# A change to a kernel

A Trainium2 kernel in raw Bass. Each change is traced through the code before it is run; then its result is given, and at the end why.

## The inputs

The reference program's inputs, by name, type and shape:

~~~text
L0_attn_x: float32 [1, 2048, 128]
L0_attn_Wq: float32 [128, 1024]
L0_attn_bq: float32 [1024]
L0_attn_Wk: float32 [128, 1024]
L0_attn_bk: float32 [1024]
L0_attn_Wv: float32 [128, 1024]
L0_attn_bv: float32 [1024]
L0_attn_Wo: float32 [1024, 128]
L0_attn_bo: float32 [128]
L0_ffn_ln1_w: float32 [128]
L0_ffn_ln2_w: float32 [128]
L0_ffn_Wq: float32 [128, 128]
L0_ffn_bq: float32 [128]
L0_ffn_Wk: float32 [128, 32]
L0_ffn_bk: float32 [32]
L0_ffn_Wv: float32 [128, 32]
L0_ffn_bv: float32 [32]
L0_ffn_qn_w: float32 [8]
L0_ffn_kn_w: float32 [8]
L0_ffn_Wg: float32 [8, 8]
L0_ffn_bg: float32 [8]
L0_ffn_Wo: float32 [128, 128]
L0_ffn_bo: float32 [128]
L0_ffn_Wr: float32 [128, 8]
L0_ffn_br: float32 [8]
L0_ffn_W1: float32 [8, 128, 512]
L0_ffn_b1: float32 [8, 512]
L0_ffn_W2: float32 [8, 256, 128]
L0_ffn_b2: float32 [8, 128]
L1_attn_norm_w: float32 [128]
L1_attn_in_proj_w: float32 [772, 128]
L1_attn_conv_w: float32 [256, 4]
L1_attn_conv_b: float32 [256]
L1_attn_A_log: float32 [4]
L1_attn_D: float32 [4]
L1_attn_dt_bias: float32 [4]
L1_attn_out_proj_w: float32 [128, 256]
L1_ffn_w1_w: float32 [512, 128]
L1_ffn_w1_s: float32 [512]
L1_ffn_w2_w: float32 [512, 128]
L1_ffn_w2_s: float32 [512]
L1_ffn_h1_w: float32 [512, 512]
L1_ffn_h1_s: float32 [512]
L1_ffn_h2_w: float32 [512, 512]
L1_ffn_h2_s: float32 [512]
L1_ffn_w3_w: float32 [128, 512]
L1_ffn_w3_s: float32 [128]
~~~

## The kernel

This version passes the check below. Parts that the changes do not touch are left out, as marked.

~~~python
from contextlib import ExitStack
import numpy as np
import concourse.bass as bass
import concourse.mybir as mybir
F32 = mybir.dt.float32
F32R = mybir.dt.float32r
I32, U32 = mybir.dt.int32, mybir.dt.uint32
BF16 = mybir.dt.bfloat16
ALU = mybir.AluOpType
ACT = mybir.ActivationFunctionType
X_AXIS = mybir.AxisListType.X
P = 128
T = 2048
D = 128
NT = T // P
TB = 512
NB = T // TB
TPB = TB // P
# ... lines 19 to 27 left out
DI, NH, PD = 256, 4, 64
KW = 4
MI = DI // P
FH = 512
FO = FH // P
# ... lines 33 to 42 left out
SBUFS, PBUFS = 3, 6
# ... lines 44 to 48 left out
    def mark(self, instruction):
        instruction.then_inc(self.sem, 1)
        self.n += 1
        return self.n
    def settle(self):
        self.eng.wait_ge(self.sem, self.n)
    def alone(self, instruction):
        self.mark(instruction)
        self.settle()
def over(ap, n):
    return ap.unsqueeze(len(ap.shape)).broadcast_to(list(ap.shape) + [n])
def product(pe, dst, w, x, start, stop):
    (wh, wl), (xh, xl) = w, x
    pe.matmul(dst, wh, xh, start=start, stop=False)
    pe.matmul(dst, wh, xl, start=False, stop=False)
    return pe.matmul(dst, wl, xh, start=False, stop=stop)
def along(ap, n):
    return ap.unsqueeze(1).broadcast_to([ap.shape[0], n] + list(ap.shape[1:]))
def build(nc, io, out):
    ctx = ExitStack()
    with ctx:
        def sb(name, cols, dt=F32, rows=P):
            return ctx.enter_context(nc.sbuf_tensor(name, [rows, cols], dt))
        def sem(name):
            return ctx.enter_context(nc.semaphore(name))
        res = sb("res", NT * D)[:, :].rearrange("p (i d) -> p i d", i=NT)
# ... lines 75 to 78 left out
        with ExitStack() as first_names:
            xn, xnT, row, r1, r2, r3 = (first_names.enter_context(nc.sbuf_tensor(name, [P, cols], F32))
# ... lines 81 to 93 left out
        w3s_bc = small[:, 384:512]
# ... lines 95 to 106 left out
        convw = row[:, 284:292].rearrange("p (m k) -> p m k", m=MI)
# ... lines 108 to 119 left out
        qkv = r2[:, 16384:17920].rearrange("p (b i c) -> p b i c", b=2, i=TPB)
        rot = r2[:, 17920:18560].rearrange("p (i h d) -> p i h d", i=TPB, d=QD)
        rot_a = r2[:, 18560:18880].rearrange("p (i d h) -> p i d h", i=TPB, d=4)
        rot_b = r2[:, 18880:19200].rearrange("p (i d h) -> p i d h", i=TPB, d=4)
        sq_first = r1[:, 0:640].rearrange("p (i d h) -> p i d h", i=TPB, d=QD)
        sq = r2[:, 18560:19200].rearrange("p (i d h) -> p i d h", i=TPB, d=QD)
# ... lines 126 to 144 left out
        kvb = r2[:, 20224:20480].rearrange("p (j c) -> p j c", j=HC)
# ... lines 146 to 169 left out
        homes = ((r1, 12352, 5), (r1, 13120, 7), (r2, 8192, TPB))
        h2_rows = [a[:, at + HOME * i:at + HOME * i + DT] for a, at, n in homes for i in range(n)]
        h2 = [a[:, 0:D] for a in h2_rows]
        token_columns = [a[:, at:at + HOME * n].rearrange("p (i c) -> p i c", i=n)[:, :, D]
                         for a, at, n in homes]
        w1f, w2f = r2[:, 16384:20480], xnT
# ... lines 176 to 205 left out
        ysb = r3[:, 0:SLOTS * D].rearrange("p (t d) -> p t d", t=SLOTS)
# ... lines 207 to 217 left out
        hs_ = r2[:, 10240:10240 + SLOTS * DT].rearrange("p (t d) -> p t d", t=SLOTS)
        xsh, xsl = r1r[:, 8192:8192 + SLOTS * D], r1r[:, 11136:11136 + SLOTS * D]
        athf = r2[:, 13312:13824].rearrange("p (b f) -> p b f", b=2)
        xsf = r1[:, 8192:8192 + AHEAD * D]
        inp = r2[:, 0:772]
        owT = r2[:, 772:1028].rearrange("p (m d) -> p m d", m=MI)
        f1 = r2[:, 1028:1540]
        f2 = r2[:, 1540:2052]
        fh1 = r2[:, 2052:4100].rearrange("p (k o) -> p k o", k=FO)
        fh2 = r2[:, 4100:6148].rearrange("p (k o) -> p k o", k=FO)
        f3 = r2[:, 6148:6660].rearrange("p (k d) -> p k d", k=FO)
        f12f, f12hf, f12lf = r2[:, 1028:2052], r2r[:, 18500:19524], r2r[:, 1028:2052]
# ... lines 230 to 234 left out
        fal = r2r[:, 6660:8708].rearrange("p (k t) -> p k t", k=FO)
        fbh = r2r[:, 14336:16384].rearrange("p (k t) -> p k t", k=FO)
        fbl = r2r[:, 8708:10756].rearrange("p (k t) -> p k t", k=FO)
        xnTh, xnTl = xnr[:, :], r2r[:, 12292:14340]
        FSPLIT = [(f12f, f12hf, f12lf)] + [(fh2[:, k, :], fh2h[k], fh2l[:, k, :]) for k in range(FO)] + [(fh1, fh1h, fh1l)]
# ... lines 240 to 246 stand in the diff
        cdiag = r2[:, 14336:15360].rearrange("p (m k j) -> p m k j", m=MI, k=KW)
        ctap = r3[:, 7024:8048].rearrange("p (m k j) -> p m k j", m=MI, k=KW)
        ctaph, ctapl = (r2r[:, 14336 + a:15360 + a].rearrange("p (m k j) -> p m k j", m=MI, k=KW) for a in (0, 1024))
        inh = r3r[:, 9216:9732]
        wzh, wCh, wBh, wBdh = inh[:, 0:256], inh[:, 256:384], inh[:, 384:512], inh[:, 384:516]
# ... lines 252 to 255 left out
        btd = r2[:, 16388:18500].rearrange("p (i c) -> p i c", i=NT)
        z2 = r1[:, 0:4096].rearrange("p (m t) -> p m t", m=MI)
        xc = r1[:, 8200:12296].rearrange("p (m t) -> p m t", m=MI)
# ... lines 259 to 266 left out
        thc = r3[:, c0 + 256:c0 + 1280].rearrange("p (m t) -> p m t", m=MI)
        fc = [r3[:, k0 + 512:k0 + 1024], r3[:, k0 + 1024:k0 + 1536], xnT[:, 1024:1536], xnT[:, 1536:2048]]
# ... lines 269 to 277 left out
        ed = r3[:, c0 + 256:c0 + 1280].rearrange("p (b h t) -> p b h t", b=2, h=NH)
        ec = r3[:, c0 + 1280:c0 + 2304].rearrange("p (b h t) -> p b h t", b=2, h=NH)
        mm = r3[:, c0 + 2304:c0 + 3328].rearrange("p (b h t) -> p b h t", b=2, h=NH)
        cs = r3[:, c0 + 3328:c0 + 4352].rearrange("p (b h t) -> p b h t", b=2, h=NH)
        dtx = r3[:, c0 + 4352:c0 + 4864].rearrange("p (b h d) -> p b h d", b=2, h=NH)
        dtw = r3[:, c0 + 4864:c0 + 5376].rearrange("p (b h d) -> p b h d", b=2, h=NH)
        hst = r3[:, c0 + 5376:c0 + 5632].rearrange("p (h d) -> p h d", h=NH)
        yg = r3[:, c0 + 5632:c0 + 6144].rearrange("p (b m t) -> p b m t", b=2, m=MI)
        ps = ctx.enter_context(nc.psum_tensor("ps", [P, 8, 512], F32))
        vw_rows = nc.dram_tensor("summary_value_rows", (HEADS * NC, D), F32, kind="Internal").ap()
        hbuf = nc.dram_tensor("rows_by_expert", (ROWS, DT), F32, kind="Internal").ap()
        bias_dram = nc.dram_tensor("bias_parts", (3, 5 * E, P), BF16, kind="Internal").ap()
        tbuf = nc.dram_tensor("rows_by_token", (1 + T + SLOTS * P, D), F32, kind="Internal").ap()
# ... lines 291 to 400 left out
        s_ce = sem("chunk_exponentials")
        s_cm = sem("chunk_operands_from_pool")
        s_cx = sem("chunk_operands_from_dve")
        s_cy = sem("chunk_outputs")
        s_cg = sem("chunk_gated")
        s_ch = sem("chunk_state_ready")
        s_co = sem("chunk_projected")
        s_ca = sem("chunk_added")
# ... lines 409 to 417 left out
        s_f4 = sem("ffn_down_products")
        s_fr = sem("ffn_scaled")
# ... lines 420 to 426 left out
        s_fin = sem("result_ready")
        s_zth = sem("z_tanh")
        s_xc = sem("convolution_silu")
        s_cst = sem("chunk_state_products")
        s_out = sem("result_stored")
# ... lines 432 to 507 left out
        PROJ = ([("XS", 0)] + early(0) + [("XS", 1)] + late(0)[:2] + early(1) + [("XS", 2)] + late(0)[2:3] + early(2)
                + [("XS", 3)] + late(0)[3:] + early(3) + [("T", 0)] + late(1) + [("T", 1)] + late(2) + late(3)
                + [("T", 2), ("T", 3), ("A", 0)])
# ... lines 511 to 526 left out
        NCH = NT
        FFN_PE = [("UP", 0, o) for o in range(FO)]
        for b in range(NB):
# ... lines 530 to 532 left out
            FFN_PE += [("DOWN", b, 0)]
# ... lines 534 to 541 left out
        def ffn_bank(what, b, o, part=0):
            return FFN_BANKS[what, b, o][part][0]
# ... lines 544 to 547 left out
        res_flat = res.rearrange("p i d -> p (i d)")
# ... lines 549 to 552 left out
        def _(sp):
            def block_loaded(q):
                sp.dma_start(res[:, 4 * q:4 * q + 4, :],
# ... lines 556 to 571 left out
            for dst, name in ((bq0, "a_bq"), (bk0, "a_bk"), (bv0, "a_bv")):
                sp.dma_start(dst, io[name]).then_inc(s_w0, 16)
            sp.dma_start(cmask, io["cmask"]).then_inc(s_w0, 16)
            sp.dma_start(bo0_bc, io["a_bo"].broadcast_to([P, D])).then_inc(s_w0, 16)
# ... lines 576 to 578 left out
            for dst, name in ((wo, "f_Wo"), (wr, "f_Wr"), (ln2, "f_ln2"), (bgc, "f_bgc")):
                sp.dma_start(dst, io[name]).then_inc(s_wrest, 16)
            for dst, name, n in ((bo_bc, "f_bo", D), (br_bc, "f_br", E), (rank, "rank", E)):
                sp.dma_start(dst, io[name].broadcast_to([P, n])).then_inc(s_wrest, 16)
            sp.dma_start(row[:, 284:292], io["s_convw"]).then_inc(s_convw, 16)
            def spread_keys(b, groups=range(NKV)):
                sp.wait_ge(s_kc, b + 1)
                for g in groups:
                    for j in range(REP):
                        sp.dma_start(kst[32 * j:32 * j + 32, g, b * TB:b * TB + TB].bitcast(F32),
# ... lines 589 to 607 left out
            def blanked(pieces):
                for c in pieces:
                    sp.wait_ge(s_exp, 2 * BLANK_AT[c])
                    sp.dma_start(hbuf[TB * c:TB * c + TB, :].rearrange("(p r) d -> p (r d)", p=P), zeros
# ... lines 612 to 640 left out
            for dst, name in ((inp, "s_inT"), (f1, "g_w1T"), (f2, "g_w2T"),
                              (normw, "s_norm"), (convb, "s_convb"), (d2, "s_D"),
                              (w1s, "g_w1s"), (w2s, "g_w2s"), (h1s, "g_h1s"), (h2s, "g_h2s")):
                sp.dma_start(dst, io[name]).then_inc(s_l1w, 16)
            sp.dma_start(owT, io["s_outT"].rearrange("(m p) d -> p m d", p=P)).then_inc(s_l1w, 16)
            for dst, name in ((fh1, "g_h1T"), (fh2, "g_h2T"), (f3, "g_w3T")):
                sp.dma_start(dst, io[name].rearrange("(k p) o -> p k o", p=P)).then_inc(s_l1w, 16)
            for dst, name, n in ((dtb, "s_dtb", NH), (alog, "s_Alog", NH), (w3s_bc, "g_w3s", D)):
                sp.dma_start(dst, io[name].broadcast_to([P, n])).then_inc(s_l1w, 16)
# ... lines 650 to 652 left out
            for t in range(AHEAD, SLOTS):
                r = ahead[t - AHEAD] if t < AHEAD + 2 * GROUP else first_row(t)
                sp.dma_start(hs_[:, t, :], hbuf[bass.ds(r, P), :]).then_inc(s_hs[(t - AHEAD) // GROUP], 16)
            sp.wait_ge(s_ysc, 16 * SLOTS)
            for q in range(NB):
                sp.dma_start(tg[:, TPB * q:TPB * q + TPB, :],
# ... lines 659 to 667 stand in the diff
            pool.memset(wg, 0.0).then_inc(s_pad, 1)
            pool.wait_ge(s_pad, 1)
            step.alone(pool.memset(vp[:, :, :, :], 0.0))
            for g in range(NKV):
                at = (QD + 1) * (g % 2) + QD
                step.mark(pool.memset(vp[:, :, g, at:at + 1], 1.0))
                step.settle()
            pool.sem_inc(s_vp, 1)
            pool.wait_ge(s_const, 16)
            at = slice(0, 32)
            step.alone(pool.tensor_copy(selk[at].rearrange("p (j y) -> p j y", j=REP), along(ident[at, at], REP)))
            pool.sem_inc(s_sel, 1)
# ... lines 680 to 686 left out
            for k in DIAG:
# ... lines 688 to 694 left out
                for n in (2 * k, 2 * k + 1):
                    pool.wait_ge(s_exp, n + 1)
                    blk = probs[:, n % PBUFS, :, off:off + P]
                    pool.affine_select(blk, blk, [[0, 2], [1, P]], ALU.is_ge, nothing, base=0,
# ... lines 699 to 708 left out
            for i in range(NT - TPB, NT):
                rows_scattered(i)
                pool.sem_inc(s_pace, 1)
# ... lines 712 to 716 left out
            pool.memset(hst, 0.0).then_inc(s_ch, 1)
            for b in range(NB):
                pool.wait_ge(s_xn2, TPB * (b + 1))
                blk = slice(TPB * b, TPB * b + TPB)
                pool.tensor_tensor(res[:, blk, :], res[:, blk, :], xn[:, blk, :], ALU.add).then_inc(s_xnd, 1)
# ... lines 722 to 725 left out
            for i in range(NCH):
                b = i % 2
                if i >= 2:
                    pool.wait_ge(s_cy, i - 1)
                pool.wait_ge(s_ce, 2 * i + 1)
# ... lines 731 to 736 stand in the diff
        def _(act):
            step = Steps(act, s_a)
            def block_roots(b):
                at = slice(TPB * b, TPB * b + TPB)
                act.wait_ge(s_var, 2 * b + 1)
# ... lines 742 to 744 left out
            def features_copied(b):
                act.wait_ge(s_xnT, b + 1)
                act.activation(xnT[:, b * TB:b * TB + TB], ps[:, b, :], ACT.Copy).then_inc(s_xnTc, 1)
# ... lines 748 to 767 left out
            act.activation(kst[:, 0, 0:TB], ps[:, 1, :], ACT.Copy).then_inc(s_skc, 1)
# ... lines 769 to 790 left out
            def first_rows_copied(t):
                act.wait_ge(s_dn, t + 1)
                at = P * (t % 2)
                act.activation(ysb[:, t, :], ps[:, 6, at:at + D], ACT.Copy).then_inc(s_yev, 1)
            for k in range(LAST_STEP + 1):
                for n in (2 * k, 2 * k + 1):
# ... lines 797 to 803 left out
                    act.activation(probs[:, n % PBUFS, :, off:TB], ps[:, b:b + 2, off:TB], ACT.Exp
                                   ).then_inc(s_exp, 1)
                if k in SUMM_EXP:
                    u = SUMM_EXP[k]
                    act.wait_ge(s_sub, u + 1)
                    blk = sc[:, u % 2, :, 0:summ_chunks(summ_tile(u)[0])]
                    act.activation(blk, blk, ACT.Exp).then_inc(s_ex, 1)
# ... lines 811 to 844 left out
            for step_ in range(AHEAD, SLOTS + 2):
# ... lines 846 to 850 left out
                if step_ >= AHEAD + 2:
                    t = step_ - 2
                    act.wait_ge(s_dn, t + 1)
                    act.activation(ysb[:, t, :], ps[:, 6 + t % 2, 0:D], ACT.Copy).then_inc(s_yev, 1)
# ... lines 855 to 873 left out
            def xs_high(b):
                act.wait_ge(s_pj, proj_done("XS", b))
                act.activation(xsTh[:, PAD + b * TB:PAD + b * TB + TB], ps[:, proj_bank("XS", b), :], ACT.Copy
                               ).then_inc(s_xsTh, 1)
            def tokens_read(b):
                for k in range(2):
                    act.wait_ge(s_pj, proj_done(f"D{k}", b))
                    act.activation(btd[:, TPB * b + 2 * k:TPB * b + 2 * k + 2, :],
                                   ps[:, proj_bank(f"D{k}", b), 0:264].rearrange("p (i c) -> p i c", c=132), ACT.Copy
                                   ).then_inc(s_pja, 1)
            def states_read(b):
                for what, dst in (("C", CT), ("B", BT)):
# ... lines 886 to 905 left out
            def xn_high(b):
                act.wait_ge(s_pj, proj_done("T", b))
# ... lines 908 to 955 left out
            def last_gelu(b, o):
                act.wait_ge(s_f3, FO * b + o + 1)
                if b:
                    act.wait_ge(s_f4, b)
                act.activation(fc[o], ps[:, ffn_bank("MID2", b, o), :], ACT.Gelu, scale=h2s[:, o:o + 1]
                               ).then_inc(s_fg3, 1)
            def decays(i):
                b = i % 2
                act.wait_ge(s_cd, NH * (i + 1))
                act.activation(ed[:, b], ed[:, b], ACT.Exp).then_inc(s_ce, 1)
                act.wait_ge(s_c1, i + 1)
                if i >= 2:
                    act.wait_ge(s_cm, 2 * (i - 1))
                    act.wait_ge(s_ch, i)
                act.activation(ec[:, b], ps[:, 1, :].rearrange("p (h t) -> p h t", h=NH), ACT.Exp).then_inc(s_ce, 1)
# ... lines 971 to 992 left out
        def _(pe):
# ... lines 994 to 1038 left out
            def first_up(t):
                e = expert_of[t] = pe.value_load(expert_i[0:1, t:t + 1], min_val=0, max_val=E - 1)
                dst = ps[:, 2 + t % 2, :]
# ... lines 1042 to 1056 left out
            def first_down(t):
                e = expert_of[t]
                dst = ps[:, 6, P * (t % 2):P * (t % 2) + D]
# ... lines 1060 to 1266 left out
            for step_ in range(AHEAD, SLOTS + 2):
                if step_ < SLOTS:
# ... lines 1269 to 1271 left out
                    dst = ps[:, 2 + t % 2, :]
# ... lines 1273 to 1275 left out
                    pe.matmul(dst, pick[0:STACK, t:t + 1].broadcast_to([STACK, P]), biases[:, 0:2 * HID],
                              start=True, stop=False)
                    pe.matmul(dst, xsh[:, x], w1h[:, cols_], start=False, stop=False)
                    pe.matmul(dst, xsh[:, x], w1l[:, cols_], start=False, stop=False)
                    pe.matmul(dst, xsl[:, x], w1h[:, cols_], start=False, stop=True).then_inc(s_up, 1)
# ... lines 1281 to 1283 left out
                if step_ >= AHEAD + 2:
                    t = step_ - 2
                    e = expert_of[t]
                    dst = ps[:, 6 + t % 2, 0:D]
                    pe.wait_ge(s_amh, t + 1)
                    pe.wait_ge(s_yev, t - 1)
                    pe.matmul(dst, pick[0:STACK, t:t + 1].broadcast_to([STACK, P]), biases[:, 2 * HID:],
                              start=True, stop=False)
                    for c in range(FC):
                        m = pe.matmul(dst, athf[:, t % 2, P * c:P * c + P], w2f[:, bass.ds(e * (FC * D) + c * D, D)],
                                      start=False, stop=(c == FC - 1))
                    m.then_inc(s_dn, 1)
                if AHEAD + 1 <= step_ <= SLOTS:
# ... lines 1297 to 1300 left out
                    else:
                        pe.wait_ge(s_amh, AHEAD)
                        pe.wait_ge(s_tap, MI)
# ... lines 1304 to 1313 left out
            pe.wait_ge(s_tap, MI + 2)
            pe.wait_ge(s_flo, FO + 3)
            def bank_free(unit):
                for bank, before in FFN_BANKS[unit]:
                    if before is None:
                        continue
# ... lines 1320 to 1326 left out
                    else:
                        pe.wait_ge(s_fr, b + 1)
            def up(b, o):
                bank_free(("UP", b, o))
                x = (xnTh[:, b * TB:b * TB + TB], xnTl[:, b * TB:b * TB + TB])
                for i in range(2):
                    cols_ = slice(FH * i + P * o, FH * i + P * o + P)
                    m = product(pe, ps[:, ffn_bank("UP", b, o, i), :], (f12hf[:, cols_], f12lf[:, cols_]), x,
                                start=True, stop=True)
                m.then_inc(s_fu, 1)
            for what, b in PROJ:
                if (what, b) == ("T", 2):
                    pe.wait_ge(s_fs, 1)
                    pe.wait_ge(s_z2, 2 * NB)
                    pe.wait_ge(s_pjv, dve_read("T", 0))
# ... lines 1342 to 1354 left out
                x = (xsTh[:, PAD + b * TB:PAD + b * TB + TB], xsTl[:, PAD + b * TB:PAD + b * TB + TB])
# ... lines 1356 to 1375 left out
                elif what in ("c0", "c1"):
                    m_ = int(what[1])
                    for k in range(KW):
                        at = slice(b * TB + k, b * TB + k + TB)
                        m = product(pe, ps[:, bank, :], (ctaph[:, m_, k, :], ctapl[:, m_, k, :]),
                                    (xsTh[:, at], xsTl[:, at]), start=(k == 0), stop=(k == KW - 1))
                    m.then_inc(s_pj, 1)
                elif what == "T":
# ... lines 1384 to 1387 left out
                else:
                    pe.wait_ge(s_av, 1)
                    pe.matmul(ps[:, bank, 0:NT * NH], tri, av.rearrange("p i h -> p (i h)"), start=True, stop=True)
                    pe.matmul(ps[:, bank, P:2 * P], av2.rearrange("p r i h -> p (r i h)"), tri, start=True, stop=True
                              ).then_inc(s_pj, 1)
            def middle(b, o):
# ... lines 1394 to 1397 left out
                for k in range(FO):
                    pe.wait_ge(s_fal, FO * b + k + 1)
                    m = product(pe, ps[:, ffn_bank("MID1", b, o), :], (fh1h[:, k, out_cols], fh1l[:, k, out_cols]),
                                (fah[:, k, :], fal[:, k, :]), start=(k == 0), stop=(k == FO - 1))
                m.then_inc(s_f2, 1)
            def last(b, o):
                bank_free(("MID2", b, o))
                out_cols = slice(P * o, P * o + P)
                for k in range(FO):
                    pe.wait_ge(s_fbl, FO * b + k + 1)
                    m = product(pe, ps[:, ffn_bank("MID2", b, o), :], (fh2h[k][:, out_cols], fh2l[:, k, out_cols]),
                                (fbh[:, k, :], fbl[:, k, :]), start=(k == 0), stop=(k == FO - 1))
                m.then_inc(s_f3, 1)
            def down(b):
# ... lines 1412 to 1420 stand in the diff
                    pe.wait_ge(s_cx, 2 * i)
                    pe.wait_ge(s_ce, 2 * i)
                toks = slice(P * i, P * i + P)
                pe.matmul(ps[:, 0, 0:P], BT[:, toks], CT[:, toks], start=True, stop=True)
                for m_ in range(MI):
                    pe.transpose(ps[:, 0, P + P * m_:2 * P + P * m_], xc[:, m_, toks], ident)
                for half in range(2):
                    m = pe.matmul(ps[:, 1, 2 * P * half:2 * P * half + 2 * P].rearrange("p (h t) -> p h t", h=2),
                                  chunk_row[:, i:i + 1].broadcast_to([P, P]), cum_rows[half], start=True, stop=True)
                m.then_inc(s_c1, 1)
            def state(i):
                b = i % 2
                pe.wait_ge(s_cm, 2 * i + 2)
                pe.wait_ge(s_cx, 2 * i + 2)
# ... lines 1435 to 1445 stand in the diff
                    pe.wait_ge(s_ca, i)
                for m_ in range(MI):
                    m = pe.matmul(ps[:, 3, 0:D], yg[:, i % 2, m_, :], owT[:, m_, :],
                                  start=(m_ == 0), stop=(m_ == MI - 1))
                m.then_inc(s_co, 1)
            def chunk_units(s):
                if s % 2:
                    state(s // 2)
                    if s // 2 + 1 < NCH:
                        chunk(s // 2 + 1)
                elif s:
                    projected(s // 2 - 1)
# ... lines 1458 to 1465 left out
            for b in range(NB):
# ... lines 1467 to 1472 left out
                for o in range(FO):
                    last(b, o)
                    if o == FO - 1:
                        chunk_units(SLOT(b, FO + o))
                    if b < NB - 1:
                        up(b + 1, o)
# ... lines 1479 to 1485 stand in the diff
            def statistics(b):
                dve.wait_ge(s_x[b], 16)
                for i in range(TPB * b, TPB * b + TPB):
                    step.mark(dve.bn_stats(stats[:, i, :], res[:, i, :]))
                step.settle()
# ... lines 1491 to 1493 left out
            def normed(b):
# ... lines 1495 to 1497 left out
                for i in range(TPB * b, TPB * b + TPB):
                    dve.tensor_scalar(xn[:, i, :], res[:, i, :], mv[:, i, 0:1], rstd[:, i:i + 1],
# ... lines 1500 to 1534 left out
            def values_placed(b):
# ... lines 1536 to 1541 left out
                dve.sem_inc(s_vp, 1)
# ... lines 1543 to 1554 left out
            def keys_split(b, pieces=range(2)):
                flat = rot.rearrange("p i h d -> p (i h) d")
                if 0 in pieces:
# ... lines 1558 to 1560 left out
                    step.alone(dve.tensor_tensor(flat, flat, over(inverse_, QD), ALU.mult))
# ... lines 1562 to 1570 left out
                dve.sem_inc(s_ksplit, 1)
            def split(b):
# ... lines 1573 to 1577 left out
                dve.sem_inc(s_split, 1)
# ... lines 1579 to 1602 left out
            dve.tensor_copy(qst[:, 0, 0:TB], ps[:, 0, :]).then_inc(s_sqc, 1)
# ... lines 1604 to 1616 left out
            def head_roots(b, piece):
                v, y, y_bits, t = ssq[:, b], rr[:, b], rr[:, b].bitcast(I32), r2[:, 18560:18640]
# ... lines 1619 to 1626 left out
            def tokens_numbered():
# ... lines 1628 to 1634 left out
                step.alone(dve.tensor_scalar(rows_left, rows_left, float(T), None, ALU.add))
                step.alone(dve.tensor_scalar(unused, tile_no, float(P), rows_left, ALU.mult, ALU.add))
            def tokens_of_slots(tiles_of):
                at = slice(tiles_of.start, tiles_of.stop)
                step.alone(dve.scalar_tensor_tensor(lead_t[:, at], hs_[:, at, D], 0.0, unused[:, at], ALU.is_equal, ALU.mult))
                dve.tensor_tensor(token_u[:, at], lead_t[:, at], hs_[:, at, D], ALU.add).then_inc(s_tok, 1)
# ... lines 1641 to 1714 left out
            def bias_split(piece):
                if not piece:
                    step.alone(dve.memset(biases, 0.0))
                    dve.sem_inc(s_biasz, 1)
                    return
                rest = bias_rows if piece == 1 else bias_rest
                for q in (range(0, 1), range(1, 3))[piece - 1]:
# ... lines 1722 to 1725 left out
                    dve.sem_inc(s_bpart, 1)
# ... lines 1727 to 1761 left out
            def taps_on_diagonals(m):
# ... lines 1763 to 1766 left out
                if m == MI - 1:
                    dve.sem_inc(s_diag, 1)
# ... lines 1769 to 1787 left out
            for _, kind, n in events:
# ... lines 1789 to 1794 left out
                if kind == 2:
                    w = summ_chunks(summ_tile(n)[0])
                    blk = sc[:, n % 2, :, 0:w]
# ... lines 1798 to 1800 left out
                    dve.tensor_tensor(pr[:, n % 2, 0:HEADS * w].rearrange("p (h c) -> p h c", h=HEADS), blk,
                                      over(ssm_[:, n % 2, :], w), ALU.mult).then_inc(s_pr, 1)
# ... lines 1803 to 1834 left out
                if kind == 6:
                    blk = slice(TPB * (n % NB), TPB * (n % NB) + TPB)
# ... lines 1837 to 1851 left out
                if kind == 11:
                    rows_scaled(range(2 * n, 2 * n + 2))
                    if 2 * n + 2 == NT - TPB:
                        dve.sem_inc(s_h2, 1)
# ... lines 1856 to 1875 left out
                if what == "GATE":
                    continue
                dve.wait_ge(s_mf, n + 1)
                bank = ps[:, SHARED, :]
                if what == "SCORE":
                    m, i = summ_tile(which)
                    u, w = which, summ_chunks(m)
                    blk = sc[:, u % 2, :, 0:w]
                    ended = sc[:, u % 2, :, w - NC // NB:w]
                    dve.tensor_tensor(blk, bank[:, 0:HEADS * w].rearrange("p (h c) -> p h c", h=HEADS),
                                      g0[:, :, 0:w], ALU.add).then_inc(s_mr, 1)
                    dve.wait_ge(s_mr, n + 1)
                    step.alone(dve.tensor_tensor(ended, ended, along(cmask[:, 8 * i:8 * i + 8], HEADS), ALU.add))
                    step.alone(dve.tensor_reduce(smx[:, u % 2, :], blk, X_AXIS, ALU.max))
                    dve.tensor_tensor(blk, blk, over(smx[:, u % 2, :], w), ALU.subtract).then_inc(s_sub, 1)
# ... lines 1891 to 1893 left out
                elif what == "OUTPUT":
                    tile = res[:, which, :]
                    dve.tensor_tensor(tile, tile, bank[:, 0:D], ALU.add).then_inc(s_mr, 1)
                elif what == "QKV":
# ... lines 1898 to 1902 left out
                    dve.sem_inc(s_mr, 1)
                elif what == "KEYS":
                    dve.wait_ge(s_krep, key_rows(which - 1))
                    step.alone(dve.tensor_copy(keysT, bank))
                    dve.sem_inc(s_kc, 1)
                    dve.sem_inc(s_mr, 1)
                elif what == "QUERIES":
                    b, g = which
                    dve.tensor_copy(qst[:, g, b * TB:b * TB + TB], bank).then_inc(s_mr, 1)
                elif what == "KV":
                    dve.wait_ge(s_pad, 2)
                    for src, bias_, bd, scale in ((0, bk0, kbd, HD ** -0.5), (256, bv0, vbd, 1.0)):
                        step.alone(dve.tensor_tensor(kvb, bank[:, src:src + 256].rearrange("p (j c) -> p j c", j=HC),
                                                     over(bias_, NC), ALU.add))
# ... lines 1917 to 1920 left out
                        dve.sem_inc(s_kbd, 1)
                    dve.sem_inc(s_mr, 1)
                elif what in ("GMAT", "G0", "VW"):
                    dst = {"GMAT": gmat, "G0": g0, "VW": vw}[what]
                    dve.tensor_copy(dst.rearrange("p a b -> p (a b)"), bank).then_inc(s_mr, 1)
                    if what == "VW":
                        dve.memset(zeros, 0.0).then_inc(s_blank, 1)
                elif what == "ATT":
# ... lines 1929 to 1935 left out
                    for odd in range(2):
                        g = 2 * a + odd
                        at = (QD + 1) * odd
                        step.mark(dve.tensor_tensor(
                            att[:, TPB * qb:TPB * qb + TPB, 32 * g:32 * g + 32].rearrange("p i (j d) -> p i j d", d=QD),
                            src[:, :, at:at + QD].rearrange("p (i j) d -> p i j d", i=TPB),
                            over(rden[:, odd, 0:NQ].rearrange("p (i j) -> p i j", i=TPB), QD), ALU.mult))
                    step.settle()
                    dve.sem_inc(s_mr, 1)
                elif what == "WO":
                    blk = xn[:, TPB * which:TPB * which + TPB, :]
                    dve.tensor_tensor(blk, blk, bank.rearrange("p (i d) -> p i d", d=D), ALU.add).then_inc(s_mr, 1)
# ... lines 1948 to 1958 left out
                    if which == NB - 1:
                        dve.sem_inc(s_var, 1)
                elif what in ("OT", "XT"):
                    dve.tensor_copy(oT, bank).then_inc(s_mr, 1)
                elif what == "BIAS":
                    step.alone(dve.tensor_copy(bias_rows[0:4 * E, :], bank[0:4 * E, 0:P]))
                    dve.sem_inc(s_mr, 1)
                elif what == "COUNT":
# ... lines 1967 to 1969 left out
                    dve.sem_inc(s_mr, 1)
# ... lines 1971 to 1979 left out
            dve.sem_inc(s_h2, 1)
# ... lines 1981 to 1986 left out
            step.mark(dve.tensor_tensor(over_ei, over(total, NT), along(thr, E), ALU.is_gt))
# ... lines 1988 to 1994 left out
            step.alone(dve.tensor_tensor(passed[:, at, 0:E - 1], along(ends[:, 0:E - 1], n), over(tile_no[:, 0:n], E - 1),
# ... lines 1996 to 1999 left out
            step.alone(dve.tensor_tensor(tiles_passed[:, at], passed[:, at, 0:E - 1], along(step_up[:, 0:E - 1], n),
# ... lines 2001 to 2017 left out
            def taps_scaled(m):
                if m == 0:
                    dve.wait_ge(s_diag, 2)
                dve.wait_ge(s_taprow, m + 1)
                dve.tensor_tensor(ctap[:, m], along(inp[:, DI + P * m:DI + P * m + P], KW),
                                  ps[:, TAP_BANK[m], :].rearrange("p (k j) -> p k j", k=KW), ALU.mult).then_inc(s_tap, 1)
            def scales_prepared():
# ... lines 2025 to 2030 stand in the diff
                step.settle()
                step.mark(dve.tensor_tensor(chunk_row, row_sums[:, 0:NT], row_sums[:, NT:2 * NT], ALU.add))
                dve.tensor_tensor(s12, w1sh, w2s, ALU.mult).then_inc(s_fs, 1)
            def residual_added(q):
                blk = slice(TPB * q, TPB * q + TPB)
                step.mark(dve.tensor_tensor(res[:, blk, :], res[:, blk, :], xn[:, blk, :], ALU.add))
            def input_low():
# ... lines 2038 to 2041 left out
                dve.sem_inc(s_inp, 1)
# ... lines 2043 to 2053 left out
            for m in range(MI):
                taps_scaled(m)
            for step_ in range(AHEAD, SLOTS + 1):
# ... lines 2057 to 2067 left out
                if step_ in (AHEAD + 7, AHEAD + 8):
                    dve.wait_ge(s_tap, MI)
# ... lines 2070 to 2077 left out
            def normalised(q):
                dve.wait_ge(s_yg[q], 16)
                blk = slice(TPB * q, TPB * q + TPB)
                step.alone(dve.tensor_tensor(res[:, blk, :], res[:, blk, :], tg[:, blk, :], ALU.add))
                for i in range(TPB * q, TPB * q + TPB):
                    step.mark(dve.bn_stats(stats[:, i, :], res[:, i, :]))
# ... lines 2084 to 2087 left out
                var = mv[:, blk, 1]
# ... lines 2089 to 2095 left out
                for i in range(TPB):
                    t = TPB * q + i
                    dve.tensor_scalar(xs[:, TPB * (q % 2) + i, :], res[:, t, :], mv[:, t, 0:1], inverse[:, q, 1, i:i + 1],
                                      ALU.subtract, ALU.mult).then_inc(s_xs, 1)
            def xs_low(b):
                dve.wait_ge(s_xsTh, b + 1)
                at = slice(PAD + b * TB, PAD + b * TB + TB)
                dve.tensor_tensor(xsTl[:, at], ps[:, proj_bank("XS", b), :], xsTh[:, at], ALU.subtract
                                  ).then_inc(s_pjv, 1)
            def centred(b):
                for t in range(TPB * b, TPB * b + TPB):
                    dve.tensor_scalar(xn[:, t, :], res[:, t, :], mv[:, t, 0:1], inverse[:, b, 0, t % TPB:t % TPB + 1],
                                      ALU.subtract, ALU.mult).then_inc(s_xn2, 1)
            def gated_z(b):
                toks = slice(b * TB, b * TB + TB)
# ... lines 2111 to 2114 left out
            def gated_c(b):
                toks = slice(b * TB, b * TB + TB)
# ... lines 2117 to 2119 left out
            def xn_low(b):
                dve.wait_ge(s_xnTh, b + 1)
                toks = slice(b * TB, b * TB + TB)
                dve.tensor_tensor(xnTl[:, toks], ps[:, proj_bank("T", b), :], xnTh[:, toks], ALU.subtract
                                  ).then_inc(s_pjv, 1)
            def up_gated(b, o):
# ... lines 2126 to 2129 left out
                dve.scalar_tensor_tensor(fa[:, o, :], fth[:, n % 2, :], 1.0, ps[:, ffn_bank("UP", b, o), :],
                                         ALU.add, ALU.mult).then_inc(s_fm, 1)
                dve.wait_ge(s_fm, n + 1)
                dve.scalar_tensor_tensor(fa[:, o, :], fa[:, o, :], s12[:, o:o + 1],
                                         ps[:, ffn_bank("UP", b, o, 1), :], ALU.mult, ALU.mult).then_inc(s_fg, 1)
# ... lines 2135 to 2143 left out
            step.alone(dve.tensor_tensor(du, btd[:, :, P:P + NH], along(dtb, NT), ALU.add))
# ... lines 2145 to 2156 left out
            step.alone(dve.scalar_tensor_tensor(av, dt, -1.0, along(ea, NT), ALU.mult, ALU.mult))
            dve.tensor_copy(av2, along(av.rearrange("p i h -> p (i h)"), 2).rearrange(
# ... lines 2159 to 2171 left out
            step.mark(dve.tensor_copy(cums, bank[:, 0:NT * NH].rearrange("p (i h) -> p i h", i=NT)))
# ... lines 2173 to 2178 left out
            for half in range(2):
                dve.tensor_tensor(cum_rows[half], along(cum_parts, 2), over(head_row[:, 2 * half:2 * half + 2], P),
# ... lines 2181 to 2188 left out
            def chunk_started(i):
                b = i % 2
                dve.wait_ge(s_c1, i + 1)
                if i >= 2:
                    dve.wait_ge(s_cm, 2 * (i - 1))
                    dve.wait_ge(s_cst, i - 1)
                for h in range(NH):
                    dve.tensor_scalar(ed[:, b, h, :], ps[:, 1, P * h:P * h + P], cums_f[:, NH * i + h:NH * i + h + 1],
                                      0.0, ALU.subtract, ALU.min).then_inc(s_cd, 1)
                dve.tensor_tensor(gm[:, b, :], ps[:, 0, 0:P], tri, ALU.mult).then_inc(s_cx, 1)
                step.mark(dve.tensor_tensor(dtx[:, b], ps[:, 0, P:P + DI].rearrange("p (h d) -> p h d", h=NH),
                                            over(dt_f[:, NH * i:NH * i + NH], PD), ALU.mult))
# ... lines 2201 to 2233 stand in the diff
            for o in range(1, FO):
                if o > 1:
                    up_gated(0, o)
                gated_low(0, o - 1)
            for b in range(NB):
                for o in range(2 * FO):
# ... lines 2240 to 2246 left out
                    if s % 2:
                        if s >= 3:
                            chunk_added(s // 2 - 1)
                        if o == 1 and b:
                            finished(b - 1)
# ... lines 2252 to 2258 left out
                    else:
                        state_carried(s // 2 - 1)
                        chunk_started(s // 2)
                        weighted(s // 2)
                    if o >= FO and b < NB - 1:
# ... lines 2264 to 2271 stand in the diff
    f = {k: np.asarray(v) for k, v in inputs.items()}
    row_ = lambda a: a.reshape(1, -1)
    cols = lambda a, n: a.reshape(n, P).T
    inT = f["L1_attn_in_proj_w"].T
    def heads_inner(q, k, v):
        qk = np.concatenate([q.reshape(-1, NQ, QD), k.reshape(-1, NKV, QD)], axis=1)
        return np.concatenate([qk.transpose(0, 2, 1).reshape(len(q), -1), v], axis=1)
    arrays = {
        "x": f["L0_attn_x"][0],
        "a_WqT": f["L0_attn_Wq"].T, "a_Wk": f["L0_attn_Wk"], "a_Wv": f["L0_attn_Wv"], "a_Wo": f["L0_attn_Wo"],
# ... lines 2282 to 2293 left out
        "s_inT": np.concatenate([inT[:, 0:2 * DI], inT[:, 2 * DI + P:2 * DI + 2 * P],
                                 inT[:, 2 * DI:2 * DI + P], inT[:, 2 * DI + 2 * P:]], axis=1),
        "s_convw": f["L1_attn_conv_w"].reshape(MI, P, KW).transpose(1, 0, 2).reshape(P, -1),
        "s_convb": cols(f["L1_attn_conv_b"], MI),
        "s_D": np.repeat(f["L1_attn_D"], PD).reshape(MI, P).T,
        "s_dtb": row_(f["L1_attn_dt_bias"]), "s_Alog": row_(f["L1_attn_A_log"]),
        "s_outT": f["L1_attn_out_proj_w"].T,
        "g_w1T": f["L1_ffn_w1_w"].T, "g_w2T": f["L1_ffn_w2_w"].T,
        "g_h1T": f["L1_ffn_h1_w"].T, "g_h2T": f["L1_ffn_h2_w"].T, "g_w3T": f["L1_ffn_w3_w"].T,
# ... lines 2303 to 2308 left out
    ang = np.arange(T, dtype=np.float32)[:, None] * inv[None, :]
# ... lines 2310 to 2320 left out
    out = nc.dram_tensor("out", (T, D), F32, kind="ExternalOutput").ap()
    build(nc, io, out)
    r = run_bass_kernel_spmd(nc, [{f"in_{k}": a for k, a in arrays.items()}], core_ids=[0])
    return r.results[0]["out"].reshape(1, T, D)
~~~

## The check

Each version is built for the chip and then run in the instruction-level simulator with its race detector on. The run must end, and the outputs must be finite and agree with the reference within bounds. A version can fail by a data race, a semaphore race, a deadlock, NaN or inf, wrong values, a read of memory that it has not written, or a refusal by the build. The simulator fills memory that was never written with NaN and refuses most reads of bytes that still belong to an earlier tile.

## Change 1, to the kernel above

~~~diff
--- before.py
+++ after.py
@@ -240,7 +240,6 @@
         fa = r2[:, 6660:8708].rearrange("p (k t) -> p k t", k=FO)
         fb = r2[:, 8708:10756].rearrange("p (k t) -> p k t", k=FO)
         fth = r2[:, 10756:11780].rearrange("p (b t) -> p b t", b=2)
-        fst = r2[:, 11780:12292].rearrange("p (i d) -> p i d", i=TPB)
         PAD = KW - 1
         xsTh, xsTl = r2r[:, 6660:6660 + PAD + T], r2r[:, 8711:8711 + PAD + T]
         xs = r2[:, 10762:11786].rearrange("p (i d) -> p i d", i=2 * TPB)
@@ -659,9 +658,12 @@
                              tbuf[1 + TB * q:1 + TB * q + TB, :].rearrange("(i p) d -> p i d", p=P)).then_inc(s_yg[q], 16)
             for b in range(NB):
                 sp.wait_ge(s_fin, b + 1)
-                sp.dma_start(out[TB * b:TB * b + TB, :].rearrange("(i p) d -> p i d", p=P),
-                             res[:, TPB * b:TPB * b + TPB, :]).then_inc(s_out, 16)
-            sp.wait_ge(s_out, 16 * NB)
+                n = TPB if b < NB - 1 else TPB - 1
+                sp.dma_start(out[TB * b:TB * b + P * n, :].rearrange("(i p) d -> p i d", p=P),
+                             res[:, TPB * b:TPB * b + n, :]).then_inc(s_out, 16)
+            sp.wait_ge(s_fin, NB + 1)
+            sp.dma_start(out[T - P:T, :], res[:, NT - 1, :]).then_inc(s_out, 16)
+            sp.wait_ge(s_out, 16 * (NB + 1))
         @block.gpsimd
         def _(pool):
             step = Steps(pool, s_g)
@@ -731,6 +733,9 @@
                 pool.wait_ge(s_cx, 2 * i + 1)
                 pool.tensor_tensor(mm[:, b], ed[:, b], along(gm[:, b, :], NH), ALU.mult).then_inc(s_cm, 1)
                 pool.wait_ge(s_ce, 2 * i + 2)
+                if not i:
+                    pool.sem_inc(s_cm, 1)
+                    continue
                 pool.tensor_tensor(cs[:, b], ec[:, b], along(CT[:, P * i:P * i + P], NH), ALU.mult
                                    ).then_inc(s_cm, 1)
         @block.scalar
@@ -1412,9 +1417,19 @@
                 bank_free(("DOWN", b, 0))
                 pe.wait_ge(s_fg3, FO * (b + 1))
                 for i in range(TPB):
+                    joined = TPB * b + i == NCH - 1
+                    dst = ps[:, 3, 0:D] if joined else ps[:, ffn_bank("DOWN", b, 0), P * i:P * i + P]
+                    if joined:
+                        pe.wait_ge(s_ca, NCH - 1)
                     for k in range(FO):
-                        m = pe.matmul(ps[:, ffn_bank("DOWN", b, 0), P * i:P * i + P], fc[k][:, P * i:P * i + P],
-                                      f3[:, k, :], start=(k == 0), stop=(k == FO - 1))
+                        m = pe.matmul(dst, fc[k][:, P * i:P * i + P], f3[:, k, :], start=(k == 0),
+                                      stop=(k == FO - 1 and not joined))
+                    if TPB * b + i == NCH - 2:
+                        m.then_inc(s_f4, 1)
+                if b == NB - 1:
+                    pe.wait_ge(s_cg, NCH)
+                    for m_ in range(MI):
+                        m = pe.matmul(dst, yg[:, (NCH - 1) % 2, m_, :], owT[:, m_, :], start=False, stop=(m_ == MI - 1))
                 m.then_inc(s_f4, 1)
             def chunk(i):
                 if i:
@@ -1435,11 +1450,13 @@
                 pe.wait_ge(s_ch, i + 1)
                 for h in range(NH):
                     dst = ps[PD * (h % 2):PD * (h % 2) + PD, 2, P * (h // 2):P * (h // 2) + P]
-                    pe.matmul(dst, dtx[:, b, h, :], mm[:, b, h, :], start=True, stop=False)
-                    m = pe.matmul(dst, hst[:, h, :], cs[:, b, h, :], start=False, stop=True)
+                    m = pe.matmul(dst, dtx[:, b, h, :], mm[:, b, h, :], start=True, stop=(i == 0))
+                    if i:
+                        m = pe.matmul(dst, hst[:, h, :], cs[:, b, h, :], start=False, stop=True)
                 m.then_inc(s_cy, 1)
-                pe.matmul(ps[:, 2, DI:2 * DI], btd[:, i, 0:P], dtw[:, b].rearrange("p h d -> p (h d)"),
-                          start=True, stop=True).then_inc(s_cst, 1)
+                if i < NCH - 1:
+                    pe.matmul(ps[:, 2, DI:2 * DI], btd[:, i, 0:P], dtw[:, b].rearrange("p h d -> p (h d)"),
+                              start=True, stop=True).then_inc(s_cst, 1)
             def projected(i):
                 pe.wait_ge(s_cg, i + 1)
                 if i:
@@ -1479,7 +1496,6 @@
                     if o < FO - 1:
                         chunk_units(SLOT(b, FO + o))
                 down(b)
-            projected(NCH - 1)
         @block.vector
         def _(dve):
             step = Steps(dve, s_v)
@@ -2025,6 +2041,7 @@
                 step.mark(dve.tensor_reduce(row_sums, ident.rearrange("p (q h) -> p q h", h=NH), X_AXIS, ALU.add))
                 step.mark(dve.tensor_reduce(head_row, ident.rearrange("p (q h) -> p h q", h=NH), X_AXIS, ALU.add))
                 step.mark(dve.tensor_scalar(owT, owT, 0.5, None, ALU.mult))
+                step.mark(dve.tensor_tensor(f3, f3, along(w3s_bc, FO), ALU.mult))
                 step.mark(dve.tensor_scalar(d2, d2, 0.5, None, ALU.mult))
                 step.mark(dve.tensor_scalar(hconvb, convb, 0.5, None, ALU.mult))
                 step.mark(dve.tensor_scalar(w1sh, w1s, 0.5, None, ALU.mult))
@@ -2201,33 +2218,40 @@
             def weighted(i):
                 b = i % 2
                 step.settle()
+                if i == NCH - 1:
+                    dve.sem_inc(s_cx, 1)
+                    return
                 dve.wait_ge(s_ce, 2 * i + 1)
                 dve.tensor_tensor(dtw[:, b], dtx[:, b], over(ed[:, b, :, P - 1], PD), ALU.mult).then_inc(s_cx, 1)
             def state_carried(i):
                 b = i % 2
-                dve.wait_ge(s_cst, i + 1)
-                dve.wait_ge(s_ce, 2 * i + 2)
-                step.mark(dve.tensor_tensor(hst, hst, over(ec[:, b, :, P - 1], PD), ALU.mult))
+                if i < NCH - 1:
+                    dve.wait_ge(s_cst, i + 1)
+                    dve.wait_ge(s_ce, 2 * i + 2)
+                    step.mark(dve.tensor_tensor(hst, hst, over(ec[:, b, :, P - 1], PD), ALU.mult))
+                else:
+                    dve.wait_ge(s_cy, NCH)
                 if i >= 2:
                     dve.wait_ge(s_co, i - 1)
                 for m_ in range(MI):
                     step.mark(dve.scalar_tensor_tensor(yg[:, b, m_, :], xc[:, m_, P * i:P * i + P], d2[:, m_:m_ + 1],
                                                        ps[:, 2, P * m_:P * m_ + P], ALU.mult, ALU.add))
                 step.settle()
-                dve.tensor_tensor(hst, hst, ps[:, 2, DI:2 * DI].rearrange("p (h d) -> p h d", h=NH), ALU.add
-                                  ).then_inc(s_ch, 1)
+                if i < NCH - 1:
+                    dve.tensor_tensor(hst, hst, ps[:, 2, DI:2 * DI].rearrange("p (h d) -> p h d", h=NH), ALU.add
+                                      ).then_inc(s_ch, 1)
                 dve.tensor_tensor(yg[:, b], yg[:, b], z2[:, :, P * i:P * i + P], ALU.mult).then_inc(s_cg, 1)
             def chunk_added(i):
                 dve.wait_ge(s_co, i + 1)
                 dve.tensor_tensor(res[:, i, :], res[:, i, :], ps[:, 3, 0:D], ALU.add).then_inc(s_ca, 1)
             def down_added(b):
                 dve.wait_ge(s_f4, b + 1)
-                dve.tensor_tensor(fst, ps[:, ffn_bank("DOWN", b, 0), :].rearrange("p (i d) -> p i d", i=TPB),
-                                  along(w3s_bc, TPB), ALU.mult).then_inc(s_fr, 1)
+                dve.wait_ge(s_ca, TPB * b + TPB - 1)
+                n = TPB if b < NB - 1 else TPB - 1
+                blk = res[:, TPB * b:TPB * b + n, :]
+                dve.tensor_tensor(blk, blk, ps[:, ffn_bank("DOWN", b, 0), 0:D * n].rearrange("p (i d) -> p i d", i=n),
+                                  ALU.add).then_inc(s_fr, 1)
                 dve.wait_ge(s_fr, b + 1)
-                dve.wait_ge(s_ca, TPB * b + TPB - 1)
-                blk = res[:, TPB * b:TPB * b + TPB, :]
-                step.alone(dve.tensor_tensor(blk, blk, fst, ALU.add))
             def finished(b):
                 dve.wait_ge(s_ca, TPB * (b + 1))
                 dve.sem_inc(s_fin, 1)
@@ -2264,8 +2288,10 @@
                         up_gated(b + 1, o - FO)
             state_carried(NCH - 1)
             down_added(NB - 1)
-            chunk_added(NCH - 1)
-            finished(NB - 1)
+            dve.sem_inc(s_fin, 1)
+            dve.wait_ge(s_f4, NB + 1)
+            dve.tensor_tensor(res[:, NT - 1, :], res[:, NT - 1, :], ps[:, 3, 0:D],
+                              ALU.add).then_inc(s_fin, 1)
 def kernel(**inputs):
     import concourse.bacc as bacc
     from concourse.bass_utils import run_bass_kernel_spmd
~~~

### Trace

1. The diff, hunk by hunk.
 - Name `fst` (r2 11780:12292) goes.
 - SP stores block 3 as tiles 12..14, then tile 15 on its own. `s_fin` reaches 5 and `s_out` reaches 80.
 - Pool skips `cs` for i=0 and replaces its increment with `sem_inc(s_cm)`.
 - PE `down`: tile 15 goes to `ps[:, 3, 0:D]` and `yg`/`owT` matmuls are joined to it. `s_f4` gains one increment.
 - PE `state`: no `hst` matmul at i=0, no state product at i=15. The final `projected(15)` goes.
 - DVE: `f3` is multiplied by `w3s_bc`.
 - DVE `weighted`, `state_carried`, `down_added` and the tail are altered (`s_cx`, `s_cst`, `s_ch`, `s_cg`, `s_fr`, `s_ca`, `s_fin`).

2. `fst`. Its only printed uses, the write and read in `down_added`, are both replaced. `xs` overlaps it but keeps its own range. Any use in a left-out line cannot be seen.

3. `f3` scaling. `f3` is [P,4,128] and `along(w3s_bc, FO)` is [P,4,128], both SBUF fp32, so the operands are legal for DVE. The column factor of the output d goes inside the product: sum over k of fc·(f3·w3s) equals the old result. The loads of `f3` and `w3s_bc` increment `s_l1w`, the same semaphore as `owT`, `d2`, `convb` and `w1s`, which the neighbouring lines already read. DVE's wait on it stands in a left-out line. Of the counts of `s_l1w`, only the full one could cover any of these loads, since all share this one semaphore. For the PE reader, the mark is followed by `step.settle()`, then `s12` carries `then_inc(s_fs, 1)`, and PE does `pe.wait_ge(s_fs, 1)` at ("T", 2), well before any `down`. The write is therefore ordered before the first matmul read. `FSPLIT` does not contain `f3`, so no split copy is left unscaled.

4. Chunk 0 on Pool. After the change mm(0) gives one increment and `sem_inc` another. The latter is a sequencer instruction and may fire while mm(0) still runs. Can `state(0)` then read `mm` too soon? It waits `s_cm >= 2`, which needs both unless mm(1) supplies one. mm(1) waits `s_cx >= 3`, the third coming from gm(1) after `s_c1 >= 2`. PE issues chunk(1) after state(0) (`state(s // 2)` then `chunk(s // 2 + 1)`). So no third increment can exist at that wait, and the count closes it. Later waits are `2 * (i - 1)` and 2i+2, with totals still two per chunk.

5. Chunk 0 on PE. For i=0 the `mm` matmul has start=True, stop=True and carries `s_cy` on h=3; `cs` is not read, so its unwritten bytes stay untouched. `hst` is zero at that point, so dropping its product changes nothing. `pe.wait_ge(s_ch, 1)` remains, and then `s_cst` reaches DVE, so Pool's memset of `hst` stays ordered before DVE's multiply. `ec(0)` is still produced and is read after `s_ce >= 2`; its overwriter decays(2) waits `s_ch >= 2`, which follows that read.

6. A middle chunk, i=7. `s_cm` reaches 16, `s_cx` 16, and PE writes `cs`, `mm` and state products as before. DVE waits `s_cst >= 8` and `s_ce >= 16`, then adds to `hst`, raising `s_ch` to 9. This is identical to the old path.

7. Last chunk, i=15. `weighted(15)` settles `dtx` and raises `s_cx` to 32. Could Pool's `s_cx >= 31` be met by this increment without gm(15)? gm is ahead of `dtx` in DVE's FIFO, and the settle waits for `dtx` to complete, so gm is finished first. state(15) needs `s_cm` 32, `s_cx` 32 and `s_ch` 16: the memset plus state_carried(0..14) give exactly 16. `s_cst` ends at 15. Its printed waits peak at 15 in `state_carried(14)` and at 14 in `chunk_started(15)`, so none starves. `dtw(15)` is neither written nor read. DVE now waits `s_cy >= 16` before reading bank 2. That increment sits on the last matmul of state(15), and per the Trainium skill's TensorE page matmuls complete in program order, so PE is out of bank 2.

8. `yg(15)`. The wait `s_co >= 14` is met by projected(0..13). The two halves are marked, settled, and then the z2 multiply raises `s_cg` to 16.

9. PE's tail. Taking slots as eight per block, SLOT(3,6)=30 runs projected(14), the last `last` is followed by state(15) at slot 31, and then comes down(3). The definition of SLOT is left out; `s // 2` and the NCH guard fit this numbering. In down(3), tiles 12, 13 and 14 go to the DOWN bank at columns 0, 128 and 256, and tile 14 raises `s_f4` from 3 to 4. Tile 15 waits `s_ca >= 15`, which chunk_added(14) gives at DVE slot 31 once `s_co >= 15`. So bank 3 is drained before the start=True overwrite. The four k matmuls run with start only at k=0 and stop=False. Then `s_cg >= 16` is awaited and two `yg` matmuls accumulate with start=False on the same 128 partitions and columns. Nothing else opens a group in bank 3 between them, so the PSUM page's rule on `first_mm` clearing another group's bits is not met. The final increment makes `s_f4` 5.

10. Is there a cycle at the end? DVE: state_carried(15) needs `s_cy` 16, issued by PE before down(3). PE then blocks on `s_cg` 16, which DVE gives without needing down(3). DVE next waits `s_f4 >= 4`, which PE raised ahead of its `s_cg` wait. The chain is acyclic.

11. `down_added`. `s_fr` now comes after a wait on `s_ca >= 4b+3`. For b=0 that is 3, for b=1 it is 7, for b=3 it is 15. Can a PE `bank_free` on `s_fr` be starved? `s_ca` is raised only by DVE itself, and the old body waited for the same value at the same place before proceeding, so the needed chunk_added calls are already issued and their `s_co` waits passed. The add reads one PSUM operand and one SBUF operand, with shapes [P,4,128], or [P,3,128] from 0:384. Its completion is awaited by `dve.wait_ge(s_fr, b + 1)`, which takes over from `step.alone`, so a later chunk_added(4b+3) sees finished data.

12. Bank conflict for block 3: after `s_f4 >= 4` PE writes bank 3 only, while DVE reads the DOWN bank. The passing code had bank 3 and DOWN's bank as separate uses; the FFN_BANKS table itself is left out.

13. The increments of `s_f4`: last_gelu(3) waits 3, met by down(0..2). The fourth comes after `s_fg3 >= 16`, hence after every gelu. The DVE waits of 4 and 5 match PE order.

14. Output. finished(0..2) give `s_fin` 3. `sem_inc` after the awaited add gives 4, with tiles 12..14 complete by `s_ca` 15 and `s_fr` 4. SP stores rows 1536..1919 as i=3. DVE waits `s_f4 >= 5`, adds bank 3 into tile 15 (FFN plus SSM contribution, each once) and raises `s_fin` to 5. SP stores rows 1920..2047, a [128,128] pair. The five DMAs sharing `s_out` have one wait, for all 80. Tile 15's earlier residual add is the block instruction that also covers tiles 12..14, so its ordering is shared with chunk_added(12).

15. Weighing. No fault is found. The riskiest new access is PE's write of tile 15 into bank 3 and its accumulation over `yg`; `pe.wait_ge(s_ca, NCH - 1)` and `pe.wait_ge(s_cg, NCH)` close it. What remains open is the unseen `s_l1w` wait ahead of the `f3` scaling and the unseen slot table. The forecast is that the version passes.

Verdict before the run: it passes the check (chance of passing: 88 in 100).

### Result

The version passed the check. It also gave the right result on a Trainium2 chip.

## Why change 1 passed

A near version failed with a data race:

~~~text
PsumBankConflict: PSUM bank conflict (core 0): DVE READ(ps) and the earlier PE WRITE(ps) both use PSUM bank 7, partitions 0-31, and nothing orders them: the earlier instruction is PE instruction #2932 and engine DVE is only synchronized with PE instructions through #2926.
Prior Instruction I-7873 :  PE Matmult out=[dt.float32@ps_set+3968:[[4096, 128], [1, 128]]] in=[dt.float32@r2_set+900:[[20480, 128], [1, 128]], dt.float32@r3_set+9600:[[10080, 128], [1, 128]]] start_tensor_calc=False stop_tensor_calc=True tile_size=(128, 128) tile_position=(0, 0)  update:S[ffn_down_products]++1
[cut]
~~~

From that version to this one:

~~~diff
--- before.py
+++ after.py
@@ -1419,5 +1419,7 @@
                 for i in range(TPB):
                     joined = TPB * b + i == NCH - 1
-                    dst = ps[:, ffn_bank("DOWN", b, 0), P * i:P * i + P]
+                    dst = ps[:, 3, 0:D] if joined else ps[:, ffn_bank("DOWN", b, 0), P * i:P * i + P]
+                    if joined:
+                        pe.wait_ge(s_ca, NCH - 1)
                     for k in range(FO):
                         m = pe.matmul(dst, fc[k][:, P * i:P * i + P], f3[:, k, :], start=(k == 0),
@@ -2289,5 +2291,5 @@
             dve.sem_inc(s_fin, 1)
             dve.wait_ge(s_f4, NB + 1)
-            dve.tensor_tensor(res[:, NT - 1, :], res[:, NT - 1, :], ps[:, ffn_bank("DOWN", NB - 1, 0), P * (TPB - 1):],
+            dve.tensor_tensor(res[:, NT - 1, :], res[:, NT - 1, :], ps[:, 3, 0:D],
                               ALU.add).then_inc(s_fin, 1)
 def kernel(**inputs):
~~~

The risky spot is the tail, where DVE drains block 3's DOWN bank while PE is still producing tile 15. PE raises `s_f4` to 4 after tile 14, so `down_added(NB - 1)` may read columns 0:384 while PE runs the four `fc`/`f3` matmuls and two `yg`/`owT` matmuls of tile 15. What keeps this right is `dst = ps[:, 3, 0:D] if joined else ...`, which puts tile 15 in another bank.

The near version kept tile 15 in the DOWN bank. Its message names a PE write at `ps_set+3968`: 3968 - 7·512 = 384 in bank 7, tile 15's columns. DVE was synchronized only through #2926 and the write is #2932, six later, which matches four plus two matmuls if #2926 is tile 14's last. Its operand `r2_set+900` is `owT` at m_=1. The DVE read is likely that of `down_added(NB - 1)`.

The rule comes from the skill's PSUM page and the message: two engines need ordering per bank and 32-partition quadrant, even at disjoint columns.

Bank 3 is also DVE's source in `chunk_added`. `pe.wait_ge(s_ca, NCH - 1)` waits for the fifteenth add before tile 15 overwrites it, and `dve.wait_ge(s_f4, NB + 1)` holds the last read until the group is complete. Removing either wait was not run.

The trace in hindsight. The forecast was right. Steps 9 and 12 decided it: bank 3 is drained before reuse, and PE writes only there while DVE reads the DOWN bank. Step 12 leaned on the left-out FFN_BANKS table; the near message shows that bank is 7 for block 3.

Step 11 is loose in "the old body waited for the same value at the same place before proceeding": the old `s_ca` wait stood after the `s_fr` increment, while the new one stands before it. Its conclusion still holds. Only DVE raises `s_ca`, and the old body could pass its wait only if the needed `chunk_added` calls stood earlier in DVE's program. Their `s_co` waits therefore already came before the `s_fr` increment, so the move adds no new wait on PE. The completed run shows no deadlock. The pass also settles the doubts about the unseen `s_l1w` wait and the slot numbering for this check.

To carry over. When a semaphore increment is moved earlier so that DVE can drain part of a PSUM bank, check that PE's remaining writes go to a different bank, since disjoint columns do not separate them. Then check that the new bank's previous reader is awaited before the overwrite.
